# A change to a kernel

A Trainium2 kernel in raw Bass. Each change is traced through the code before it is run; then its result is given, and at the end why.

## The inputs

The reference program's inputs, by name, type and shape:

~~~text
x: float32 [4, 2048, 512]
ctx_1024: float32 [4, 154, 512]
g_xattn: float32 [1]
g_ffn: float32 [1]
L0_xattn_Wq: float32 [512, 512]
L0_xattn_Wk: float32 [512, 512]
L0_xattn_Wv: float32 [512, 512]
L0_xattn_Wo: float32 [512, 512]
L0_ffn_W_r: float32 [512, 512]
L0_ffn_W_k: float32 [512, 512]
L0_ffn_W_v: float32 [512, 512]
L0_ffn_mu_r: float32 [512]
L0_ffn_mu_k: float32 [512]
~~~

## The kernel

This version passes the check below. Parts that the changes do not touch are left out, as marked.

~~~python
from contextlib import ExitStack
import concourse.bass as bass
from concourse import mybir
F32 = mybir.dt.float32
F32R = mybir.dt.float32r
F16 = mybir.dt.float16
ALU = mybir.AluOpType
ACT = mybir.ActivationFunctionType
AX = mybir.AxisListType
HI, LO = 0, 1
PRODUCTS = ((HI, HI), (HI, LO), (LO, HI))
def flamingo_block(nc, x, ctx_columns, g_xattn, g_ffn, Wq, Wk, Wv, Wo, W_r, W_k, W_v, mu_r, mu_k, out):
    B, T, D = x.shape
    H = 16
    DH = D // H
    P = 128
    C = D // P
    G = H // 4
    N = 512
    TT = N // P
    BLOCKS = B * T // N
    PER_BATCH = T // N
    S = 154
    TAIL = 32
    OVER = P + TAIL - S
    SCALE = float(DH) ** -0.5
    EPS = 1e-5
    assert D == C * P == 512 and DH == 32 and C == G == TT and P < S <= P + TAIL and T % N == 0 and B == 4
# ... lines 29 to 31 left out
    kt_scratch = nc.dram_tensor("kt_scratch", [P, 2, G, B * TAIL], F32, kind="Internal").ap()
    v_scratch = nc.dram_tensor("v_scratch", [B, P, 2, D], F16, kind="Internal").ap()
    vt_scratch = nc.dram_tensor("vt_scratch", [B, TAIL, 2, D], F16, kind="Internal").ap()
    with ExitStack() as ctx:
# ... lines 36 to 56 left out
        buf4 = sb("buf4", [P, 2, C, N], F32R)
        k_all = sb("k_all", [P, G, S], F32R)
        k_low = sb("k_low", [P, G, P], F32R)
        k_tail = sb("k_tail", [P, 2, G, 4, TAIL], F32R)
        v_main = sb("v_main", [P, 2, D], F16)
        v_tail = sb("v_tail", [P, 2, G, 4, TAIL], F16)
# ... lines 63 to 68 left out
        mm = sb("mm", [P, TT, P], F32)
# ... lines 70 to 95 left out
        s_bank = [psum(f"s_bank{n}") for n in range(4)]
        o_bank, d_bank = psum("o_bank"), psum("d_bank")
        g_bank = [psum(f"g_bank{n}") for n in range(2)]
# ... lines 99 to 126 left out
        xT_done, xT_hi, xT_lo = sem("xT_done"), sem("xT_hi"), sem("xT_lo")
        q_done, q_hi, q_copied, q_lo = sem("q_done"), sem("q_hi"), sem("q_copied"), sem("q_lo")
        max_done = sem("max_done")
        reduced = sem("reduced")
        mT_done, mT_ready = sem("mT_done"), sem("mT_ready")
        scores_done = sem("scores_done")
        p_hi, p_full, p_lo = sem("p_hi"), sem("p_full"), sem("p_lo")
        av_done = sem("av_done")
        d_turned, recip_ready, recip_spread, attn32_ready = (
            sem(n) for n in ("d_turned", "recip_ready", "recip_spread", "attn32_ready"))
        attn_hi, attn_lo = sem("attn_hi"), sem("attn_lo")
        wo_done, x1_ready = sem("wo_done"), sem("x1_ready")
        x2_done, x2_ready = sem("x2_done"), sem("x2_ready")
        x2_first, carry_ready = sem("x2_first"), sem("carry_ready")
        diff_ready = sem("diff_ready")
        xn2_last, x2_half = sem("xn2_last"), sem("x2_half")
        diff_last = [sem("diff_last01"), sem("diff_last23")]
        xk_mixed, xk_hi = sem("xk_mixed"), sem("xk_hi")
        xr_mixed, xr_hi = sem("xr_mixed"), sem("xr_hi")
        xk_lo, xr_lo = sem("xk_lo"), sem("xr_lo")
        k_done, k2_ready, k2_hi, k2_lo = (sem(n) for n in ("k_done", "k2_ready", "k2_hi", "k2_lo"))
        relu_ready = [sem("relu01_ready"), sem("relu23_ready")]
        out_last = sem("out_last")
# ... lines 150 to 157 stand in the diff
        xk_bank = [(o_bank, d_bank)[c % 2] for c in range(C)]
        xr_bank = [d_bank, d_bank, o_bank, d_bank]
        K_BANK = R_BANK = V_BANK = WO_BANK = [g_bank[n] for n in (0, 1, 0, 1)]
        K_END = g_bank + s_bank[0:2]
        R_END = s_bank[2:4] + g_bank
        V_END = s_bank
        V3_END = s_bank[2]
        Q_BANK = [g_bank[n] for n in (1, 0, 1, 0)]
        K_LOADS, V_LOADS = 7, 5
        early = ((Wk, buf1, buf1_loaded), (Wq, WqT, WqT_loaded), (Wv, buf2, buf2_loaded))
        late = ((Wo, WoT, WoT_loaded), (W_k, WkT2, WkT2_loaded), (W_r, WrT, WrT_loaded), (W_v, WvT2, WvT2_loaded))
        weights = early + late
        gate_of = {len(early): gate[:, 2:3], len(weights) - 1: gate[:, 3:4]}
        EARLY_UNITS, ALL_UNITS = C * len(early), C * len(weights)
        def late_units(n):
            return range(EARLY_UNITS + (2, 6, 11)[n], EARLY_UNITS + (6, 11, 16)[n])
        ctx_loaded_at, ctx_parts = (buf3_loaded, xnT_loaded), (buf3, xnT)
        TILES, FIRST_TILE = (2, 3), (0, 2)
        KV = [(0, "k", g) for g in range(G)] + [(0, "v", m) for m in range(2)] + [
# ... lines 177 to 183 stand in the diff
        def kv_place(u, part):
            item, kind, n = KV[u]
            if kind == "v":
                return v_stage(n)[:, part, :]
            return buf4[:, part, n, 0:2 * P] if item == 0 else k_stage[:, n % 2, part, :]
        def kv_product(u):
            return kv_bank[u][:, 0:P * TILES[KV[u][0]]] if KV[u][1] == "k" else kv_bank[u][:, :]
        def w_part(u, part):
            return weights[u // C][1][:, part, u % C, :]
        def w_loaded(u):
            return weights[u // C][2][:, u % C, :]
        block = ctx.enter_context(nc.Block())
        def wait_relu(eng, i, c):
            eng.wait_ge(relu_ready[c // 2], 2 * i + c % 2 + 1)
        def later(eng, semaphore, value):
            if not isinstance(value, int) or value > 0:
                eng.wait_ge(semaphore, value)
        @block.sync
        def _(sp):
            def load_weight(u, signal):
                sp.dma_start(w_loaded(u), weights[u // C][0][P * (u % C):P * (u % C) + P, :]).then_inc(signal, 16)
            def load_ctx(item):
                first, last = P * FIRST_TILE[item], P * (FIRST_TILE[item] + TILES[item])
                sp.dma_start(ctx_loaded_at[item][:, :, 0:last - first],
                             ctx_columns[:, first:last].rearrange("(c p) n -> p c n", p=P)).then_inc(ctx_loaded[item], 16)
            def store_first_keys():
                sp.wait_ge(kv_hi, G)
                sp.wait_ge(kv_lo, G)
                sp.dma_start(kt_scratch, buf4[:, :, :, 0:P].bitcast(F32)).then_inc(k_stored, 16)
                sp.dma_start(k_scratch[0], buf4[:, :, :, P:2 * P].bitcast(F32)).then_inc(k_stored, 16)
# ... lines 214 to 218 left out
            def store_later(n):
                u = FIRST_LATER + n
                _, kind, m = KV[u]
# ... lines 222 to 232 left out
            def load_keys(i):
                later(sp, scores_done, i * SCORE_UNITS)
                b = i // PER_BATCH
                sp.dma_start(k_all[:, :, 0:P].bitcast(F32), k_scratch[b, :, HI, :, :]).then_inc(k_loaded, 16)
                sp.dma_start(k_all[:, :, P:S].bitcast(F32), kt_scratch[:, HI, :, bass.ds(b * TAIL + OVER, S - P)]).then_inc(k_loaded, 16)
                sp.dma_start(k_low[:, :, :].bitcast(F32), k_scratch[b, :, LO, :, :]).then_inc(k_loaded, 16)
                for j in range(4):
                    rows = slice(DH * j, DH * j + DH)
                    sp.dma_start(k_tail[rows, :, :, j, :].bitcast(F32), kt_scratch[rows, :, :, bass.ds(b * TAIL, TAIL)]).then_inc(k_loaded, 16)
            def load_values(i):
                later(sp, av_done, i * G)
                b = i // PER_BATCH
                for j in range(4):
                    rows = slice(DH * j, DH * j + DH)
                    sp.dma_start(v_tail[rows, :, :, j, :], vt_scratch[b].rearrange("r s (g j d) -> r s g j d", g=G, j=4)[:, :, :, j, :]).then_inc(v_loaded, 16)
# ... lines 248 to 251 left out
            def keep_x1(i):
                later(sp, out_stored[TT - 1], 16 * i)
# ... lines 254 to 262 left out
            for col, g in enumerate((g_xattn, g_ffn)):
                sp.dma_start(gate[:, col:col + 1], g.rearrange("(a n) -> a n", a=1).to_broadcast([P, 1])).then_inc(small_loaded, 16)
            for n, m in enumerate((mu_r, mu_k)):
# ... lines 266 to 329 left out
        def _(pool):
            done = [0]
            def link(ins):
                done[0] += 1
                ins.then_inc(chain["pool"], 1)
# ... lines 335 to 339 left out
            heads = place[:, 6, :].rearrange("p (g j s) -> p g j s", g=G, j=4)
            link(nc.gpsimd.memset(place[:, 6, :], 0.0))
            link(nc.gpsimd.affine_select(out=heads, in_=heads, compare_op=ALU.not_equal, fill=-1.0,
                                         base=0, pattern=[[-1, G], [-TAIL, 4], [0, TAIL]], channel_multiplier=1))
# ... lines 344 to 360 left out
            link(nc.gpsimd.memset(mm[:, :, :], 0.0))
# ... lines 362 to 374 left out
            def first_column(i):
                later(pool, r_done, i * TT)
                later(pool, carry_ready, i)
                nc.gpsimd.tensor_tensor(x2[:, :, 0], carry[:, :], flag[:, bass.ds(i, 1)].to_broadcast([P, C]), ALU.mult).then_inc(x2_first, 1)
            def difference(i, t):
                pool.wait_ge(x2_ready, i * TT + t + 1)
# ... lines 381 to 385 left out
            def q_low(i, g):
                pool.wait_ge(q_copied, i * G + g + 1)
                nc.gpsimd.tensor_tensor(buf4[:, LO, g, :], q32[g], buf4[:, HI, g, :].bitcast(F32), ALU.subtract).then_inc(q_lo, 1)
# ... lines 389 to 391 left out
            def k2_low(i, c):
                pool.wait_ge(k2_hi, i * C + c + 1)
                nc.gpsimd.tensor_tensor(buf1[:, LO, c, :], k2[c % 2], buf1[:, HI, c, :].bitcast(F32), ALU.subtract).then_inc(k2_lo, 1)
            def attn_low(i, g):
                pool.wait_ge(attn_hi, i * G + g + 1)
                nc.gpsimd.tensor_tensor(buf3[:, LO, g, :], attn32, buf3[:, HI, g, :].bitcast(F32), ALU.subtract).then_inc(attn_lo, 1)
            def output(i, t):
# ... lines 399 to 401 left out
                rows = x1[:, t, :] if t < TT - 1 else kept
                nc.gpsimd.tensor_tensor(rows, th[t % 2], rows, ALU.add).then_inc(out_ready, 1)
# ... lines 404 to 453 left out
        def _(act):
            def high(dst, src, done):
                nc.scalar.activation(dst, src, ACT.Copy).then_inc(done, 1)
            def weight_high(u):
# ... lines 458 to 462 left out
                if u // C in gate_of:
                    act.wait_ge(dve_small, 3)
                    nc.scalar.activation(w_part(u, HI), src, ACT.Copy, scale=gate_of[u // C]).then_inc(w_hi, 1)
                else:
                    high(w_part(u, HI), src, w_hi)
            def ctx_high(item):
                act.wait_ge(ctx_loaded[item], 16)
                for m in range(TILES[item]):
                    tokens = slice(P * m, P * m + P)
                    high(ctx_parts[item][:, HI, :, tokens], ctx_loaded_at[item][:, :, tokens], ctx_hi)
            def kv_high(u):
# ... lines 474 to 477 left out
                elif (item, kind, n) == (1, "v", 0):
                    act.wait_ge(v_stored, 32)
                if (item, kind, n) == (0, "v", 0):
                    act.wait_ge(mask_ready, 1)
                    nc.scalar.activation(kv_place(u, HI), kv_product(u), ACT.Copy, scale=mask[:, :]).then_inc(kv_hi, 1)
                else:
                    high(kv_place(u, HI), kv_product(u), kv_hi)
# ... lines 485 to 496 left out
            def norm2(i, t, pre):
                if t >= 2:
                    act.wait_ge(x2_done, i * TT + t - 1)
                elif pre:
# ... lines 501 to 504 left out
            def xT_high(i, t):
                act.wait_ge(xT_done, i * TT + t + 1)
                later(act, q_done, i * G)
                high(xnT[:, HI, :, P * t:P * t + P], xT_bank[t][:, :].rearrange("p (c n) -> p c n", c=C), xT_hi)
            def q_high(i, g, loop):
# ... lines 510 to 512 left out
                high(buf4[:, HI, g, :], Q_BANK[g][:, :], q_hi)
            def q_copy(i, g, loop):
# ... lines 515 to 518 left out
                nc.scalar.activation(q32[g], Q_BANK[g][:, :], ACT.Copy).then_inc(q_copied, 1)
# ... lines 520 to 522 left out
            def k2_high(i, c):
                act.wait_ge(k2_ready, i * C + c + 1)
                high(buf1[:, HI, c, :], k2[c % 2], k2_hi)
            def k_relu(i, c):
                act.wait_ge(k_done, i * C + c + 1)
                later(act, k2_lo, i * C)
                nc.scalar.activation(k2[c], K_BANK[c][:, :], ACT.Relu).then_inc(relu_ready[0], 1)
            def exps(i, g, n):
                m = 5 * g + n
                bank = score_bank[m]
                act.wait_ge(scores_done, i * SCORE_UNITS + m + 1)
                later(act, av_done, i * G + g)
                nc.scalar.activation(pq[:, n, HI, :], bank[:, :], ACT.Exp, scale=SCALE).then_inc(p_hi, 1)
                nc.scalar.activation(bank[:, :], bank[:, :], ACT.Exp, scale=SCALE).then_inc(p_full, 1)
            def tanh_r(i, t, bank=R_BANK):
# ... lines 538 to 543 left out
                nc.scalar.activation(th[t % 2], bank[t][:, :], ACT.Tanh, scale=0.5).then_inc(th_ready, 1)
            def attn_high(i, g):
                act.wait_ge(attn32_ready, i * G + g + 1)
                high(buf3[:, HI, g, :], attn32, attn_hi)
            def x2_copy(i, t):
                act.wait_ge(x2_done, i * TT + t + 1)
                later(act, r_done, i * TT)
                dst, src = x2[:, :, 1 + P * t:1 + P * t + P], x2_bank[t][:, :].rearrange("p (c n) -> p c n", c=C)
                if t < TT - 1:
                    nc.scalar.activation(dst, src, ACT.Copy).then_inc(x2_ready, 1)
                else:
                    nc.scalar.activation(dst[:, 0:2, :], src[:, 0:2, :], ACT.Copy).then_inc(x2_half, 1)
                    nc.scalar.activation(dst[:, 2:4, :], src[:, 2:4, :], ACT.Copy).then_inc(x2_ready, 1)
            def mix_high(i, dst, c, src, mixed_ready, hi_ready):
                act.wait_ge(mixed_ready, i * C + c + 1)
                high(dst[:, HI, c, :], src[c][:, :], hi_ready)
# ... lines 560 to 579 left out
            def fill_group(g):
                units = late_units(g)
                for u in units[:2]:
                    weight_high(u)
                kv_high(FIRST_LATER + 2 * g + 1)
                for u in units[2:]:
                    weight_high(u)
            def step(i, ffn, pre):
# ... lines 588 to 603 left out
                if not ffn:
                    kv_high(FIRST_LATER)
# ... lines 606 to 612 left out
                for g in range(1, G):
# ... lines 614 to 622 left out
                    if not ffn and g < 3:
                        kv_high(FIRST_LATER + 2 * g)
# ... lines 625 to 627 left out
                    elif not ffn and g < 3:
# ... lines 629 to 666 left out
        def _(dve):
# ... lines 668 to 671 left out
            def weight_low(units):
                for u in units:
                    dve.wait_ge(w_hi, u + 1)
                    if u // C in gate_of:
                        nc.vector.scalar_tensor_tensor(w_part(u, LO), w_loaded(u), gate_of[u // C], w_part(u, HI).bitcast(F32),
                                                       ALU.mult, ALU.subtract).then_inc(w_lo, 1)
                    else:
                        low(w_part(u, LO), w_loaded(u), w_part(u, HI), w_lo)
            def ctx_low(item):
                for m in range(TILES[item]):
                    parts, tokens = ctx_parts[item], slice(P * m, P * m + P)
                    dve.wait_ge(ctx_hi, FIRST_TILE[item] + m + 1)
                    low(parts[:, LO, :, tokens], ctx_loaded_at[item][:, :, tokens], parts[:, HI, :, tokens], ctx_lo)
            def kv_low_part(u):
                dve.wait_ge(kv_hi, u + 1)
                if KV[u] == (0, "v", 0):
                    nc.vector.scalar_tensor_tensor(kv_place(u, LO), kv_product(u), mask[:, :], kv_place(u, HI),
                                                   ALU.mult, ALU.subtract).then_inc(kv_lo, 1)
                elif KV[u][1] == "v":
                    nc.vector.tensor_tensor(kv_place(u, LO), kv_product(u), kv_place(u, HI), ALU.subtract).then_inc(kv_lo, 1)
                else:
                    low(kv_place(u, LO), kv_product(u), kv_place(u, HI), kv_lo)
            def moments(which, i, t, src):
                nc.vector.bn_stats(stats[:, which, t, :], src).then_inc(bn_ready[which], 1)
                dve.wait_ge(bn_ready[which], i * TT + t + 1)
                nc.vector.tensor_scalar(nm[:, which, t:t + 1], stats[:, which, t, 1:2], stats[:, which, t, 4:5], -0.5,
                                        ALU.add, ALU.mult).then_inc(mean_ready[which], 1)
                nc.vector.bn_aggr(mv[:, which, t, :], stats[:, which, t, :]).then_inc(mean_ready[which], 1)
            def moments1(i, t):
                dve.wait_ge(xa_loaded[t], 16 * (i + 1))
                moments(0, i, t, xa[:, t, :])
            ctx_low(0)
            weight_low(range(C))
            for t in range(TT):
                kv_low_part(t)
                moments1(0, t)
            dve.wait_ge(tails_ready, 1)
            nc.vector.reduce_max(mask[:, :], tail_rows[:, :], AX.X).then_inc(mask_ready, 1)
            weight_low(range(C, 2 * C))
            def xT_low(i, t):
                dve.wait_ge(xT_hi, i * TT + t + 1)
# ... lines 713 to 727 stand in the diff
                nc.vector.tensor_tensor(pq[:, n, LO, :], score_bank[5 * g + n][:, :], pq[:, n, HI, :], ALU.subtract).then_inc(p_lo, 1)
            def attend(i, g):
                n = i * G + g + 1
                dve.wait_ge(av_done, n)
                if g:
                    dve.wait_ge(attn_lo, i * G + g)
                else:
                    later(dve, xr_mixed, i * C)
                nc.vector.transpose(attn32, d_bank[:, :]).then_inc(d_turned, 1)
                dve.wait_ge(d_turned, n)
                nc.vector.reciprocal(recip[:, :], attn32.rearrange("p (q r) -> p q r", r=32)[:, :, 0]).then_inc(recip_ready, 1)
                dve.wait_ge(recip_ready, n)
                nc.vector.transpose(attn32, recip[:, :, None].to_broadcast([P, N // 32, 32])).then_inc(recip_spread, 1)
                dve.wait_ge(recip_spread, n)
                nc.vector.tensor_tensor(attn32, o_bank[:, :], attn32, ALU.mult).then_inc(attn32_ready, 1)
            def k_relu(i, c, bank=K_BANK):
                dve.wait_ge(k_done, i * C + c + 1)
                dve.wait_ge(k2_lo, i * C + c - 1)
                nc.vector.tensor_scalar(k2[c % 2], bank[c][:, :], 0.0, None, ALU.max).then_inc(relu_ready[1], 1)
            def gated(i, t, bank):
                dve.wait_ge(th_ready, i * TT + t + 1)
                dve.wait_ge(v_done, i * TT + t + 1)
                nc.vector.scalar_tensor_tensor(th[t % 2], th[t % 2], 1.0, bank[:, :], ALU.add, ALU.mult).then_inc(u_ready, 1)
# ... lines 751 to 762 left out
            def difference_last(i, half):
# ... lines 764 to 766 left out
                else:
                    dve.wait_ge(x2_ready, (i + 1) * TT)
# ... lines 769 to 771 left out
            def keep_carry(i):
                dve.wait_ge(x2_ready, (i + 1) * TT)
# ... lines 774 to 780 left out
                nc.vector.scalar_tensor_tensor(xk_bank[c][:, :], diff[:, c, :], mu[:, 1, c:c + 1], x2[:, c, 0:N], ALU.mult, ALU.add).then_inc(xk_mixed, 1)
            def mix_r(i, c, queries=True):
                if c == 0:
                    dve.wait_ge(xk_lo, (i + 1) * C)
                elif c != 2:
                    dve.wait_ge(xr_lo, i * C + (c + 1) // 2)
                elif queries:
                    dve.wait_ge(mT_ready, i + 2)
                nc.vector.scalar_tensor_tensor(xr_bank[c][:, :], diff[:, c, :], mu[:, 0, c:c + 1], x2[:, c, 0:N], ALU.mult, ALU.add).then_inc(xr_mixed, 1)
            def mix_low(i, dst, c, src, hi_ready, lo_ready):
                dve.wait_ge(hi_ready, i * C + c + 1)
                low(dst[:, LO, c, :], src[c][:, :], dst[:, HI, c, :], lo_ready)
            def xr_low(i, c):
                mix_low(i, buf2, c, xr_bank, xr_hi, xr_lo)
            def xk_low(i, c):
                mix_low(i, buf3, c, xk_bank, xk_hi, xk_lo)
            for t in range(TT):
                xT_low(0, t)
            nc.vector.memset(recip[:, :], 0.0).then_inc(u_ready, 1)
            dve.wait_ge(gates_ready, 1)
            nc.vector.tensor_scalar(gate[:, 2:3], gate_tanh[:, 0:1], 1.0, None, ALU.mult).then_inc(dve_small, 1)
            nc.vector.tensor_scalar(gate[:, 3:4], gate_tanh[:, 1:2], 0.5, None, ALU.mult).then_inc(dve_small, 1)
# ... lines 803 to 809 stand in the diff
            kv_low_part(G)
            def fill_group(g):
                units = late_units(g)
                weight_low(units[:2])
# ... lines 814 to 825 stand in the diff
                    xr_low(i - 1, 0)
                    mix_r(i - 1, 1)
                    mix_r(i - 1, 2)
                    xr_low(i - 1, 1)
                    mix_r(i - 1, 3)
                    xr_low(i - 1, 2)
                    k_relu(i - 1, 2)
                p_low(i, 0, 0)
                if ffn:
                    xr_low(i - 1, 3)
                p_low(i, 0, 1)
                p_low(i, 0, 2)
                p_low(i, 0, 3)
                if not ffn:
                    kv_low_part(FIRST_LATER)
                p_low(i, 0, 4)
                if ffn:
                    k_relu(i - 1, 3)
                if not ffn:
                    fill_group(0)
                if pre:
                    moments1(i + 1, 0)
                    moments1(i + 1, 1)
                for g in range(1, G):
# ... lines 850 to 854 left out
                    if not ffn and g == 3:
                        kv_low_part(KV_UNITS - 1)
                    if pre and g == 3:
                        xT_low(i + 1, 0)
                    p_low(i, g, 2)
                    p_low(i, g, 3)
                    if not ffn and g < 3:
                        kv_low_part(FIRST_LATER + 2 * g)
                    p_low(i, g, 4)
                    if ffn and g != 2:
                        gated(i - 1, g - 1, V_BANK[g - 1])
                    if not ffn and g < 3:
                        fill_group(g)
                    if pre and g == 1:
                        moments1(i + 1, 2)
                        moments1(i + 1, 3)
                if pre:
                    for t in range(1, TT):
                        xT_low(i + 1, t)
                attend(i, G - 1)
                if pre:
                    reduce_max(i + 1, 0)
# ... lines 877 to 887 stand in the diff
                difference_last(i, 0)
                mix_k(i, 0)
                difference_last(i, 1)
                mix_k(i, 1)
                xk_low(i, 0)
                if ffn:
                    gated(i - 1, TT - 1, V_BANK[TT - 1] if pre else V3_END)
                xk_low(i, 1)
                mix_k(i, 2)
                mix_k(i, 3)
                xk_low(i, 2)
                xk_low(i, 3)
                keep_carry(i)
            step(0, False, True)
            with dve.Fori(1, BLOCKS - 1) as i:
                step(i, True, True)
            step(BLOCKS - 1, True, False)
            last = BLOCKS - 1
            mix_r(last, 0)
            xr_low(last, 0)
            mix_r(last, 1)
            mix_r(last, 2, False)
            xr_low(last, 1)
            mix_r(last, 3)
# ... lines 912 to 915 left out
            for t in range(TT):
                gated(last, t, V_END[t])
            dve.wait_ge(x1_kept, 16 * BLOCKS)
            dve.wait_ge(u_ready, BLOCKS * TT + 1)
            nc.vector.tensor_tensor(kept, th[1], kept, ALU.add).then_inc(out_last, 1)
        @block.tensor
        def _(pe):
            def product(dst, stationary, moving, chunks, before=None):
                for c in range(chunks):
                    if before:
                        before(c)
                    for n, (s, m) in enumerate(PRODUCTS):
                        ins = nc.tensor.matmul(dst, stationary(s, c), moving(m, c), start=(c, n) == (0, 0),
                                               stop=(c, n) == (chunks - 1, len(PRODUCTS) - 1))
                return ins
            def transposed(dst, tiles):
                for n, tile in enumerate(tiles):
                    ins = nc.tensor.transpose(dst[:, P * n:P * n + P], tile, ident[:, :])
                return ins
            def cols(n):
                return slice(P * n, P * n + P)
            def rows(j):
# ... lines 938 to 943 stand in the diff
                    pe.wait_ge(kv_lo, 1)
                elif u == G:
# ... lines 946 to 953 stand in the diff
                            (lambda c: pe.wait_ge(w_lo, c + 1)) if u == 0 else None).then_inc(kv_done, 1)
                else:
                    product(kv_product(u), lambda s, c: ctx_parts[item][:, s, c, cols(n)], lambda m, c: buf2[:, m, c, :], C).then_inc(kv_done, 1)
            for u in range(G):
                keys_or_values(u)
            def xT(i, t, loop):
                pe.wait_ge(xn1_ready, i * TT + t + 1)
                if loop and t == 0:
                    pe.wait_ge(attn32_ready, i * G - 1)
                elif loop:
# ... lines 964 to 982 stand in the diff
                product(Q_BANK[g][:, :], lambda s, c: WqT[:, s, c, cols(g)], lambda m, c: xnT[:, m, c, :], C,
                        before).then_inc(q_done, 1)
            def maxima_transposed(i):
                pe.wait_ge(reduced, (i + 1) * MAX_UNITS)
                later(pe, x2_ready, i * TT - 1)
                transposed(mT_bank, [mm[:, t, :] for t in range(TT)]).then_inc(mT_done, 1)
            def head_scores(i, g):
                if g:
                    pe.wait_ge(p_lo, i * SCORE_UNITS + 5 * g)
                pe.wait_ge(q_lo, i * G + g + 1)
                for k, (s, q) in enumerate(PRODUCTS):
                    for j in range(4):
                        keys = k_all[rows(j), g, 0:P] if s == HI else k_low[rows(j), g, :]
                        nc.tensor.matmul(s_bank[j][:, :], keys, buf4[rows(j), q, g, :], start=k == 0, stop=False)
                if g == 0:
                    pe.wait_ge(mT_ready, i + 1)
                for j in range(4):
                    nc.tensor.matmul(s_bank[j][:, :], negsel[rows(j), g, DH * j:DH * j + 1].to_broadcast([DH, P]), mT[rows(j), :],
                                     start=False, stop=True).then_inc(scores_done, 1)
            def tail_scores(i, g):
                pe.wait_ge(p_lo, i * SCORE_UNITS + 5 * g + 1)
                for k, (s, q) in enumerate(PRODUCTS):
                    nc.tensor.matmul(s_bank[0][:, :], k_tail[:, s, g, :, :].rearrange("p j s -> p (j s)"), buf4[:, q, g, :],
                                     start=k == 0, stop=False)
                nc.tensor.matmul(s_bank[0][:, :], negsel[:, g, :], mT[:, :], start=False, stop=True).then_inc(scores_done, 1)
            def values(i, g, pre):
                pe.wait_ge(p_lo, i * SCORE_UNITS + 5 * g + 5)
                later(pe, attn32_ready, i * G + g)
                if g == 0:
                    pe.wait_ge(v_loaded, 16 * V_LOADS * (i + 1))
                    later(pe, x2_ready, i * TT)
                elif g == G - 1 and pre:
                    pe.wait_ge(xT_lo, (i + 1) * TT + 1)
                for n in range(2):
                    for k, (s, q) in enumerate(PRODUCTS):
                        for j in range(4):
                            v = v_main[:, s, DH * (4 * g + j):DH * (4 * g + j + 1)] if n == 0 else v_tail[:, s, g, j, :]
                            nc.tensor.matmul(o_bank[rows(j), :], v, pq[:, 4 if n else j, q, :],
                                             start=(n, k) == (0, 0), stop=(n, k) == (1, 2))
                for n in range(2):
                    for q in (HI, LO):
                        for j in range(4):
                            one = ones_main[:, :] if n == 0 else ones_tail[:, j, :]
                            ins = nc.tensor.matmul(d_bank[rows(j), :], one, pq[:, 4 if n else j, q, :],
                                                   start=(n, q) == (0, HI), stop=(n, q) == (1, LO))
                ins.then_inc(av_done, 1)
            def project(i, t, pre, before=None):
                def whole(c):
                    if before:
                        before(c)
                    if t == 0:
                        pe.wait_ge(attn_lo, i * G + c + 1)
                if t >= 2:
                    pe.wait_ge(x1_ready, i * TT + t - 1)
                elif pre:
                    pe.wait_ge(q_copied, (i + 1) * G + t + 2)
                elif t == 0:
                    pe.wait_ge(u_ready, i * TT)
# ... lines 1041 to 1055 stand in the diff
                    pe.wait_ge(q_copied, (i + 1) * G + 4)
                elif columns != (0, 1) and queries:
                    wait_relu(pe, i, columns[0] - 2)
                for e in range(C):
                    if before:
                        before(e)
                    pe.wait_ge(xk_lo, i * C + e + 1)
                    for c in columns:
                        if e == 0 and c == 1 and queries:
                            pe.wait_ge(u_ready, i * TT + 1)
                        for n, (s, m) in enumerate(PRODUCTS):
                            ins = nc.tensor.matmul(bank[c][:, :], WkT2[:, s, e, cols(c)], buf3[:, m, e, :],
                                                   start=(e, n) == (0, 0), stop=(e, n) == (C - 1, len(PRODUCTS) - 1))
                        if e == C - 1:
                            ins.then_inc(k_done, 1)
            def ffn_r(i, t):
                if t < 2:
                    wait_relu(pe, i, t + 2)
                else:
                    pe.wait_ge(u_ready, i * TT + t)
                r_product(i, t, R_BANK[t])
            def r_product(i, t, bank):
                product(bank[:, :], lambda s, c: buf2[:, s, c, cols(t)], lambda m, c: WrT[:, m, c, :], C,
                        (lambda c: pe.wait_ge(xr_lo, i * C + c + 1)) if t == 0 else None).then_inc(r_done, 1)
            def ffn_v(i, t, beside=None):
                if t == TT - 1:
                    pe.wait_ge(x1_ready, (i + 2) * TT)
                else:
                    pe.wait_ge(th_ready, i * TT + t + 1)
                v_product(i, t, V_BANK[t], beside)
            def v_product(i, t, bank, before=None):
                if t == 0:
                    pe.wait_ge(k2_lo, (i + 1) * C)
                product(bank[:, :], lambda s, c: buf1[:, s, c, cols(t)], lambda m, c: WvT2[:, m, c, :], C, before).then_inc(v_done, 1)
            def at(chunk, what):
                return lambda c: what() if c == chunk else None
            xT(0, 0, False)
            pe.wait_ge(kv_lo, G)
            for t in range(1, TT):
                xT(0, t, False)
            pe.wait_ge(w_lo, 2 * C)
            pe.wait_ge(xT_lo, TT)
            query(0, 0, False)
# ... lines 1099 to 1115 stand in the diff
                    ffn_k(i - 1, (3,))
                else:
                    keys_or_values(FIRST_LATER)
                tail_scores(i, 0)
                if ffn:
                    ffn_r(i - 1, 0)
                else:
                    keys_or_values(FIRST_LATER + 1)
                values(i, 0, pre)
                head_scores(i, 1)
                if ffn:
                    ffn_r(i - 1, 1)
                else:
                    keys_or_values(FIRST_LATER + 2)
                tail_scores(i, 1)
                if ffn:
                    ffn_v(i - 1, 0)
                else:
                    keys_or_values(FIRST_LATER + 3)
                values(i, 1, pre)
                head_scores(i, 2)
                if ffn:
                    ffn_v(i - 1, 1)
                else:
                    keys_or_values(FIRST_LATER + 4)
# ... lines 1141 to 1143 left out
                else:
                    keys_or_values(FIRST_LATER + 5)
# ... lines 1146 to 1149 left out
                elif ffn:
                    ffn_v(i - 1, 2)
                else:
                    keys_or_values(KV_UNITS - 1)
                if pre:
                    xT(i + 1, 0, True)
                tail_scores(i, 3)
                if ffn and pre:
                    ffn_v(i - 1, 2)
                if pre:
                    for t in range(1, TT):
                        xT(i + 1, t, True)
                values(i, 3, pre)
                if not ffn:
                    pe.wait_ge(w_lo, ALL_UNITS)
                    pe.wait_ge(kv_lo, KV_UNITS)
                if pre:
                    pe.wait_ge(xT_lo, (i + 2) * TT)
                    if ffn:
                        pe.wait_ge(th_ready, i * TT)
                    query(i + 1, 0, True)
                    if ffn:
                        pe.wait_ge(u_ready, i * TT)
                    query(i + 1, 1, True, at(2, lambda: maxima(i + 1, 0)))
                    pe.wait_ge(q_copied, (i + 1) * G + 1)
# ... lines 1175 to 1181 stand in the diff
                    pe.wait_ge(x1_ready, i * TT + 3)
                    query(i + 1, 3, True, at(3, lambda: x2_transposed(i, 2)))
# ... lines 1184 to 1198 stand in the diff
            step(BLOCKS - 1, True, False)
            pe.wait_ge(x1_ready, BLOCKS * TT)
            ffn_k(BLOCKS - 1, (0, 1), queries=False)
            for c in (2, 3):
                ffn_k(BLOCKS - 1, (c,), queries=False, bank=K_END)
            for t in range(TT):
                if t == 0:
                    pe.wait_ge(u_ready, (BLOCKS - 1) * TT + 1)
                elif t >= 2:
                    wait_relu(pe, BLOCKS - 1, t - 2)
                r_product(BLOCKS - 1, t, R_END[t])
            for t in range(TT):
                if t < 2:
                    wait_relu(pe, BLOCKS - 1, t + 2)
                else:
                    pe.wait_ge(th_ready, (BLOCKS - 1) * TT + t - 1)
                v_product(BLOCKS - 1, t, V_END[t])
NAMES = ("x", "ctx_1024", "g_xattn", "g_ffn", "L0_xattn_Wq", "L0_xattn_Wk", "L0_xattn_Wv", "L0_xattn_Wo",
         "L0_ffn_W_r", "L0_ffn_W_k", "L0_ffn_W_v", "L0_ffn_mu_r", "L0_ffn_mu_k")
def kernel(**inputs):
    import numpy as np
    import concourse.bacc as bacc
# ... lines 1221 to 1223 left out
    for name in NAMES:
# ... lines 1225 to 1227 left out
        elif name == "ctx_1024":
# ... lines 1229 to 1235 left out
~~~

## The check

Each version is built for the chip and then run in the instruction-level simulator with its race detector on. The run must end, and the outputs must be finite and agree with the reference within bounds. A version can fail by a data race, a semaphore race, a deadlock, NaN or inf, wrong values, a read of memory that it has not written, or a refusal by the build. The simulator fills memory that was never written with NaN and refuses most reads of bytes that still belong to an earlier tile.

## Change 1, to the kernel above

~~~diff
--- before.py
+++ after.py
@@ -150,8 +150,11 @@
         r_done, th_ready, v_done, u_ready, out_ready = (sem(n) for n in ("r_done", "th_ready", "v_done", "u_ready", "out_ready"))
         SCORE_UNITS = G * 5
         score_bank = [s_bank[n % 4] for _ in range(G) for n in range(5)]
-        ROUNDS = [[(g, t) for t in range(3)] for g in range(3)] + [[(g, 3) for g in range(3)], [(3, t) for t in range(3)], [(3, 3)]]
-        MAX_UNITS = 4 * len(ROUNDS)
+        ROUNDS = [(g, range(TT)) for g in range(3)] + [(3, range(3)), (3, range(3, TT))]
+        SHARED, ALONE = ((0, 2), (1, 3)), ((0,), (1,), (2,), (3,))
+        ROUND_UNITS = [SHARED + ALONE if len(tiles) == TT else ALONE for _, tiles in ROUNDS]
+        FIRST_UNIT = [sum(len(units) for units in ROUND_UNITS[:r]) for r in range(len(ROUNDS) + 1)]
+        MAX_UNITS = FIRST_UNIT[-1]
         xT_bank = [d_bank, s_bank[1], s_bank[2], s_bank[3]]
         x2_bank = [(o_bank, d_bank)[t % 2] for t in range(TT)]
         mT_bank = o_bank
@@ -177,7 +180,7 @@
             (1, "k", 0), (1, "k", 1), (1, "v", 0), (1, "k", 2), (1, "v", 1), (1, "k", 3), (1, "v", 2)]
         KV_UNITS, FIRST_LATER = len(KV), G + 2
         LATER_STORES = [16 * (B - 1) if kind == "k" else 16 for _, kind, _ in KV[G + 2:]]
-        kv_bank = s_bank[0:3] + s_bank[0:1] + [o_bank, d_bank] + [g_bank[n % 2] for n in range(7)]
+        kv_bank = s_bank[0:3] + s_bank[0:1] + [g_bank[(n + 1) % 2] for n in range(9)]
         k_stage = place[:, 0:3, :].rearrange("p a n -> p (a n)").bitcast(F32R).rearrange("p (h s n) -> p h s n", h=2, s=2)
         def v_stage(m):
             return place[:, (4, 7, 6)[m], :].bitcast(F16).rearrange("p (s n) -> p s n", s=2)
@@ -713,15 +716,18 @@
                 cols = slice(P * t, P * t + P)
                 src = xT_bank[t][:, :].rearrange("p (c n) -> p c n", c=C)
                 nc.vector.tensor_tensor(xnT[:, LO, :, cols], src, xnT[:, HI, :, cols].bitcast(F32), ALU.subtract).then_inc(xT_lo, 1)
-            def reduce_max(i, r, heads=range(4)):
-                (g, t), pairs = ROUNDS[r][0], len(ROUNDS[r])
-                for j in heads:
-                    if r == j == 0:
+            def reduce_max(i, r):
+                g, tiles = ROUNDS[r]
+                for n, heads in enumerate(ROUND_UNITS[r]):
+                    if r == n == 0:
                         later(dve, mT_done, i)
-                    dve.wait_ge(max_done, i * MAX_UNITS + 4 * r + j + 1)
-                    scores = s_bank[j][:, 0:S * pairs].rearrange("p (n s) -> p n s", n=pairs)
-                    column = TAIL * j + g
-                    maxima = mm[:, t:t + pairs, column] if ROUNDS[r][-1][1] > t else mm[:, t, column:column + pairs]
+                    dve.wait_ge(max_done, i * MAX_UNITS + FIRST_UNIT[r] + n + 1)
+                    if len(heads) == 2:
+                        bank, pairs, maxima = (o_bank, d_bank)[n], 2, mm[:, TT - 1, TAIL * n + g:P:2 * TAIL]
+                    else:
+                        first, pairs = tiles[0], min(len(tiles), 3)
+                        bank, maxima = s_bank[heads[0]], mm[:, first:first + pairs, TAIL * heads[0] + g]
+                    scores = bank[:, 0:S * pairs].rearrange("p (n s) -> p n s", n=pairs)
                     nc.vector.reduce_max(maxima, scores, AX.X).then_inc(reduced, 1)
             def p_low(i, g, n):
                 dve.wait_ge(p_full, i * SCORE_UNITS + 5 * g + n + 1)
@@ -803,7 +809,7 @@
             dve.wait_ge(dve_small, 3)
             dve.wait_ge(consts_ready, 1)
             dve.wait_ge(small_loaded, 64)
-            for r in range(4):
+            for r in range(3):
                 reduce_max(0, r)
                 if r < 3:
                     weight_low(range(2 * C + 2 * r, 2 * C + 2 * r + 2))
@@ -814,12 +820,12 @@
                 kv_low_part(FIRST_LATER + 2 * g + 1)
                 weight_low(units[2:])
             def step(i, ffn, pre):
+                reduce_max(i, 3)
+                if ffn:
+                    mix_r(i - 1, 0)
+                else:
+                    kv_low_part(G + 1)
                 reduce_max(i, 4)
-                if ffn:
-                    mix_r(i - 1, 0)
-                else:
-                    kv_low_part(G + 1)
-                reduce_max(i, 5)
                 if not ffn:
                     ctx_low(1)
                 if ffn:
@@ -877,11 +883,7 @@
                     reduce_max(i + 1, 1)
                     reduce_max(i + 1, 2)
                 residual(i, 0, pre)
-                if pre:
-                    reduce_max(i + 1, 3, (0, 1))
                 residual(i, 1, pre)
-                if pre:
-                    reduce_max(i + 1, 3, (2, 3))
                 residual(i, 2, pre)
                 residual(i, 3, pre)
                 norm2_last(i)
@@ -938,6 +940,8 @@
                 return slice(DH * j, DH * j + DH)
             def keys_or_values(u):
                 item, kind, n = KV[u]
+                if u in (G, G + 1):
+                    pe.wait_ge(q_copied, u - 1)
                 if u == 0:
                     pe.wait_ge(ctx_lo, TILES[0])
                 elif u == 3:
@@ -946,8 +950,7 @@
                     pe.wait_ge(w_lo, 3 * C)
                 elif u == FIRST_LATER:
                     pe.wait_ge(ctx_lo, TILES[0] + TILES[1])
-                    pe.wait_ge(q_copied, G)
-                elif u > FIRST_LATER + 1:
+                if u >= FIRST_LATER:
                     pe.wait_ge(kv_lo, u - 1)
                 if kind == "k":
                     product(kv_product(u), lambda s, c: buf1[:, s, c, cols(n)], lambda m, c: ctx_parts[item][:, m, c, 0:P * TILES[item]], C,
@@ -964,19 +967,35 @@
                     pe.wait_ge(p_lo, i * SCORE_UNITS - 4 + t)
                 transposed(xT_bank[t], [xa[:, t, cols(c)] for c in range(C)]).then_inc(xT_done, 1)
             def maxima(i, r):
+                g, tiles = ROUNDS[r]
                 if r == 0:
                     pe.wait_ge(k_loaded, 16 * K_LOADS * (i + 1))
                     later(pe, p_lo, i * SCORE_UNITS)
+                    later(pe, attn32_ready, i * G)
                     pe.wait_ge(xT_lo, (i + 1) * TT)
                 else:
-                    pe.wait_ge(reduced, i * MAX_UNITS + 4 * r)
-                pe.wait_ge(q_hi, i * G + ROUNDS[r][-1][0] + 1)
-                for n, (g, t) in enumerate(ROUNDS[r]):
-                    for j in range(4):
-                        ins = nc.tensor.matmul(s_bank[j][:, S * n:S * n + S], buf4[rows(j), HI, g, cols(t)], k_all[rows(j), g, :],
-                                               start=True, stop=True)
-                        if n == len(ROUNDS[r]) - 1:
-                            ins.then_inc(max_done, 1)
+                    pe.wait_ge(reduced, i * MAX_UNITS + FIRST_UNIT[r])
+                pe.wait_ge(q_hi, i * G + g + 1)
+                def unit(t, j, bank, n):
+                    return nc.tensor.matmul(bank[:, S * n:S * n + S], buf4[rows(j), HI, g, cols(t)], k_all[rows(j), g, :],
+                                            start=True, stop=True)
+                if len(tiles) < TT:
+                    for n, t in enumerate(tiles):
+                        for j in range(4):
+                            ins = unit(t, j, s_bank[j], n)
+                            if n == len(tiles) - 1:
+                                ins.then_inc(max_done, 1)
+                    return
+                for j in range(4):
+                    unit(0, j, s_bank[j], 0)
+                unit(3, 0, o_bank, 0)
+                unit(3, 1, d_bank, 0)
+                for j in (2, 3, 0, 1):
+                    unit(1, j, s_bank[j], 1)
+                unit(3, 2, o_bank, 1).then_inc(max_done, 1)
+                unit(3, 3, d_bank, 1).then_inc(max_done, 1)
+                for j in range(4):
+                    unit(2, j, s_bank[j], 2).then_inc(max_done, 1)
             def query(i, g, loop, before=None):
                 if not loop:
                     later(pe, q_copied, g - 1)
@@ -1041,15 +1060,17 @@
                 else:
                     pe.wait_ge(th_ready, i * TT)
                 product(WO_BANK[t][:, :], lambda s, c: buf3[:, s, c, cols(t)], lambda m, c: WoT[:, m, c, :], C, whole).then_inc(wo_done, 1)
-            def x2_transposed(i, t):
+            def x2_transposed(i, t, pre=True):
                 if t < TT - 1:
                     pe.wait_ge(xn2_ready, i * (TT - 1) + t + 1)
                 else:
                     pe.wait_ge(xn2_last, i + 1)
-                if t < 2:
+                if t >= 2:
+                    pe.wait_ge(x2_ready, i * TT + t - 1)
+                elif pre:
+                    pe.wait_ge(reduced, (i + 1) * MAX_UNITS + FIRST_UNIT[3])
+                else:
                     pe.wait_ge(attn32_ready, (i + 1) * G)
-                else:
-                    pe.wait_ge(x2_ready, i * TT + t - 1)
                 transposed(x2_bank[t], [xn2[t % 2][:, cols(c)] for c in range(C)]).then_inc(x2_done, 1)
             def ffn_k(i, columns, queries=True, before=None, bank=K_BANK):
                 if columns == (0, 1) and queries:
@@ -1099,17 +1120,16 @@
             query(0, 1, False, at(1, lambda: maxima(0, 0)))
             query(0, 2, False, at(1, lambda: maxima(0, 1)))
             query(0, 3, False, at(1, lambda: maxima(0, 2)))
+            keys_or_values(G)
             maxima(0, 3)
-            keys_or_values(G)
-            maxima(0, 4)
             def step(i, ffn, pre):
                 if ffn:
                     ffn_k(i - 1, (0, 1))
-                    maxima(i, 5)
+                    maxima(i, 4)
                     ffn_k(i - 1, (2,), before=at(2, lambda: maxima_transposed(i)))
                 else:
                     keys_or_values(G + 1)
-                    maxima(i, 5)
+                    maxima(i, 4)
                     maxima_transposed(i)
                 head_scores(i, 0)
                 if ffn:
@@ -1175,7 +1195,7 @@
                     query(i + 1, 2, True, at(3, lambda: maxima(i + 1, 1)))
                     project(i, 0, pre, at(3, lambda: maxima(i + 1, 2)))
                     project(i, 1, pre)
-                    project(i, 2, pre, at(0, lambda: maxima(i + 1, 3)))
+                    project(i, 2, pre)
                     x2_transposed(i, 0)
                     project(i, 3, pre)
                     x2_transposed(i, 1)
@@ -1184,15 +1204,15 @@
                     x2_transposed(i, 3)
                     if ffn:
                         ffn_v(i - 1, 3)
-                    maxima(i + 1, 4)
+                    maxima(i + 1, 3)
                 else:
                     ffn_r(i - 1, 3)
                     for t in range(3):
                         project(i, t, pre)
-                    x2_transposed(i, 0)
+                    x2_transposed(i, 0, pre)
                     project(i, 3, pre)
-                    x2_transposed(i, 1)
-                    v_product(i - 1, 3, V3_END, lambda c: x2_transposed(i, c) if c >= 2 else None)
+                    x2_transposed(i, 1, pre)
+                    v_product(i - 1, 3, V3_END, lambda c: x2_transposed(i, c, pre) if c >= 2 else None)
             step(0, False, True)
             with pe.Fori(1, BLOCKS - 1) as i:
                 step(i, True, True)
~~~

### Trace

1. Hunks in order.
 - `ROUNDS`/`MAX_UNITS`: five rounds with a table of reduction units.
 - `kv_bank`: units 4 and 5 leave `o_bank`/`d_bank`; units 4 to 12 alternate in `g_bank`.
 - `reduce_max`: new slices of `mm`; reads `o_bank`/`d_bank` as well as `s_bank`.
 - DVE prologue and `step`: rounds 0–2 early, rounds 3 and 4 in the next step; two split calls between residuals are removed.
 - `keys_or_values`: waits on `q_copied` and `kv_lo`.
 - `maxima`: new order, two extra banks, new wait on `attn32_ready`.
 - `x2_transposed`: waits on `reduced` when `pre`.
 - PE prologue and `step`: `keys_or_values(G)` before `maxima(0, 3)`; calls renumbered.

2. Counts. `ROUND_UNITS` has lengths 6, 6, 6, 4, 4, so `FIRST_UNIT` is 0, 6, 12, 18, 22, 26 and `MAX_UNITS` is 26. Increments of `max_done` in a full round: o_bank, d_bank, then four from `unit(2, j, ...)`, six in all, in the order in which `SHARED + ALONE` is reduced. Rounds 3 and 4 give four each. TensorE matmuls complete in program order, so unit n waits for its own producer, and the last matmul to each bank carries the increment: o_bank's last is `unit(3, 2)`, s_bank[j]'s last is `unit(2, j)`. The counts agree.

3. Shapes and coverage. A full round puts tiles 0, 1, 2 of head j at columns 0, 154, 308 of s_bank[j]: 462 of 512. Tile 3 goes to o_bank (heads 0, 2) and d_bank (heads 1, 3), 308 columns each. The output `mm[:, TT - 1, TAIL * n + g:P:2 * TAIL]` with g = 1, n = 1 is columns 33 and 97, heads 1 and 3, in bank order. The alone units write `mm[:, 0:3, 32j + g]`. Round 3 writes the same three tiles for g = 3; round 4 has first 3, pairs 1 and writes tile 3. All 64 maxima are written once. VectorE has one PSUM input, which is legal.

4. Does `start=True` on several column ranges of one bank destroy a neighbour? The Trainium skill's PSUM page says that `first_mm` clears bits over the bank but not data. Every product here is a single matmul with start and stop, so nothing accumulates across. Closed.

5. Do different row tiles write one bank at once? The page warns that such writes collide. o_bank takes row group 0 (`unit(3, 0)`), then row group 2 (`unit(3, 2)`). Between them the queue holds `for j in (2, 3, 0, 1): unit(1, j, ...)`. `unit(1, 0)` uses row group 0 again, so it cannot stream there until `unit(3, 0)` has left those rows. The TensorE page says that matmuls start and end in program order, so `unit(3, 2)` starts behind `unit(1, 0)`, thus behind the stream of `unit(3, 0)`. d_bank is alike: `unit(1, 1)` lies between rows 1 and 3. Only the last cycles of drain are not excluded by this argument, and `unit(1, 0)` itself takes 154 columns while `unit(3, 2)` also waits for `unit(1, 2)`. The spacing holds on this reading.

6. Who else holds o_bank and d_bank when round 0 writes them? Block 0: d_bank held `xT(0, 0)`, closed by `wait_ge(xT_lo, TT)`. Units 4 and 5 no longer use these banks. Block i+1: `values(i, 3)` wrote both and `attend(i, 3)` reads both; `later(pe, attn32_ready, i * G)` with i+1 requires 4(i+1), the final read of o_bank, and the earlier `transpose(attn32, d_bank)` precedes it through `d_turned`. Closed for first, middle and last block.

7. After round 2, who writes o_bank and d_bank? `x2_transposed(i, 0)` and `(i, 1)` wait `reduced` ≥ 26(i+1) + 18, that is rounds 0–2 wholly read. In the last step `pre` is False, no maxima follow, and the wait is `attn32_ready`; the three calls pass `pre`. t = 2, 3 wait on `x2_ready`, as before. `maxima_transposed` needs all 26. Closed.

8. s_bank reuse: round r > 0 waits `FIRST_UNIT[r]`, so all previous units are reduced. Round 0 waits `p_lo` 20i and `xT_lo`. For block 0, `wait_ge(kv_lo, G)` covers units 0–3. Closed.

9. `kv_bank` against `Q_BANK` = g1, g0, g1, g0. Unit 4 is g1 and waits `q_copied` ≥ 3, so query 2 is evacuated. Unit 5 is g0 and waits 4, so query 3 is. Unit 6 (g1) waits `kv_lo` ≥ 5, unit 4 read; unit 7 (g0) waits 6; unit 12 (g1) waits 11, unit 10 read. The removed `q_copied` G at unit 6 is implied by unit 5's wait. After that, `wait_ge(kv_lo, KV_UNITS)` precedes query(1, 0). `KV` has 4 + 2 + 7 = 13 units and the list has 4 + 9. Closed.

10. Deadlock in block 0? PE: query 3 with round 2, unit 4, round 3, unit 5, round 4. DVE: rounds 0–2 with weight units 8–13 between, `kv_low_part(4)`, round 3, `kv_low_part(5)`, round 4. Unit 4 needs `w_lo` 12, reached after round 1's weights. Round 3 needs `reduced` 18. Round 4 needs 22, and DVE passes `kv_low_part(5)` since unit 5 is issued before round 4. This is consistent, provided that ACT copies query 2 before awaiting unit 4 and query 3 before unit 5; its prologue is left out.

11. Deadlock in the loop? `maxima(i+1, 0)` now waits for `attend(i, 3)`, which DVE issues after the last `xT_low` and before `reduce_max(i+1, 0)`. `attend` needs `av_done` from `values(i, 3)`, earlier on PE, and `attn_lo` for g = 2 from ACT and Pool. If ACT put `q_high(i+1, 1)` ahead of `attn_high(i, 2)` a cycle would follow; those lines are left out, though group 2's attend is placed inside the g loop. Rounds 1 and 2 need `q_hi` 2 and 3 of the block; round 3 needs 4, after query(i+1, 3). `project(i, 2)` needs residual 0, which follows round 2; round 2 sits within `project(i, 0)`. At the next step DVE does round 3, `mix_r`, round 4, while PE, which issued round 3 at the end of the prior step, does `ffn_k(0, 1)`, round 4; `ffn_k` needs `xk_lo`, finished in the prior step. No cycle in the printed lines.

12. Does `mix_r(i, 0)` writing d_bank before round 4 hurt? Rounds 3 and 4 use only s_bank, and the d_bank maxima were read by the same DVE queue and counted before `x2_transposed`. Closed.

13. Weighing: every count, bank handover and index closes. The riskiest new access is two row tiles sharing o_bank and d_bank in one round, closed by the `(2, 3, 0, 1)` spacing and TensorE order; next comes the unseen ACT order for `q_copied`. The forecast is a pass, with a bank conflict or a deadlock as the residue.

Verdict before the run: it passes the check (chance of passing: 77 in 100).

### Result

The version failed with a data race.

~~~text
PsumBankConflict: PSUM bank conflict (core 0): PE WRITE(o_bank) and the earlier PE WRITE(o_bank) both use PSUM bank 4, partitions 0-31, and nothing orders them: the earlier instruction is PE instruction #84 and engine PE is only synchronized with PE instructions through #76. PSUM collision: two Tensor Engine matmuls from different row tiles (stationary operands at SBUF partitions 0 and 64, tiling mode 32x128) write the same PSUM bank quadrant (partitions 0-127 and 0-127) without ordering. The PE array runs different row tiles of one tiling mode concurrently; on trn2 this is NRT error 1004 (PSUM_COLLISION) at 4 or more fp32 columns per matmul and silently wrong sums at 1-2 columns.
Prior Instruction I-2658 :  PE Matmult out=[dt.float32@o_bank_set:[[512, 128], [1, 154]]] in=[dt.float32r@k_all_set:[[616, 32], [1, 154]], dt.float32r@buf4_set+384:[[4096, 32], [1, 128]]] start_tensor_calc=True stop_tensor_calc=True tile_size=(32, 128) tile_position=(0, 0) 
Current Instruction I-2664 :  PE Matmult out=[dt.float32@o_bank_set+154:[[512, 128], [1, 154]]] in=[dt.float32r@k_all_set+39424:[[616, 32], [1, 154]], dt.float32r@buf4_set+262528:[[4096, 32], [1, 128]]] start_tensor_calc=True stop_tensor_calc=True tile_size=(32, 128) tile_position=(64, 0)  update:S[max_done]++1
~~~

## Trying a fix

Step 5 closed this pair wrongly. Prior I-2658, PE instruction #84, reads buf4 at +384 and partition 0: `unit(3, 0, o_bank, 0)`. Current I-2664, at partition 64 and output offset 154, is `unit(3, 2, o_bank, 1)`. PE is synchronized only through #76, so five matmuls lie between them but no wait. Queue order and spacing do not order different row tiles of one tiling mode writing one bank quadrant. The change set this off by putting heads 0 and 2 in o_bank; heads 1 and 3 in d_bank repeat it. A repair that keeps the shared banks must put the first head's completion before the second head's write. An own semaphore raised by `unit(3, 1, d_bank, 0)` covers both banks, since matmuls complete in order, and leaves the `max_done` counts alone. Across rounds the `reduced` wait already orders the tiles.

~~~diff
--- before.py
+++ after.py
@@ -128,4 +128,5 @@
         q_done, q_hi, q_copied, q_lo = sem("q_done"), sem("q_hi"), sem("q_copied"), sem("q_lo")
         max_done = sem("max_done")
+        shared_first = sem("shared_first")
         reduced = sem("reduced")
         mT_done, mT_ready = sem("mT_done"), sem("mT_ready")
@@ -990,7 +991,8 @@
                     unit(0, j, s_bank[j], 0)
                 unit(3, 0, o_bank, 0)
-                unit(3, 1, d_bank, 0)
+                unit(3, 1, d_bank, 0).then_inc(shared_first, 1)
                 for j in (2, 3, 0, 1):
                     unit(1, j, s_bank[j], 1)
+                pe.wait_ge(shared_first, i * 3 + r + 1)
                 unit(3, 2, o_bank, 1).then_inc(max_done, 1)
                 unit(3, 3, d_bank, 1).then_inc(max_done, 1)
~~~

Rounds 0 to 2 each raise `shared_first` once, so block i, round r waits for 3i + r + 1, already issued on the same queue. That orders both bank pairs and cannot deadlock by itself; the next increment follows the wait. The risks are the number of semaphores in use and a second fault hidden behind this early stop, such as the left-out ACT order against the new `q_copied` and `attn32_ready` waits. A pass is more likely than not. Chance of passing: 82 in 100.

The patched version passed the check.

The run confirms that completion of `unit(3, 1, d_bank, 0)`, awaited before `unit(3, 2, o_bank, 1)`, supplies the missing order in o_bank and d_bank; the patched version was not run on a chip. It cures the fault and keeps the shared banks. It gives up issuing the second heads and the `unit(2, j, ...)` products before that completion. Separate increments on `unit(3, 0, ...)` and `unit(3, 1, ...)`, each awaited before its own bank's second head, would serve too.

## Why change 1 failed

The deciding rule is in the message and the Trainium skill's PSUM page: different row tiles must not write one bank at the same time, and software must order them. Before the change, `maxima` wrote only head j into `s_bank[j]`.

Overlapping writes would harm a chip. Whether these two overlap there is not shown: the message reports that nothing orders them, and neither version was run on a chip.

The trace in hindsight. Step 5 went wrong. It found the exact pair, cited the warning, and then accepted "The spacing holds on this reading". It assumed that an intervening `unit(1, 0)` on row group 0 counts as ordering, while admitting that the last cycles of drain were not excluded. The PSUM page asks software to synchronize row tiles; queue distance is no synchronization. Step 13 repeats the error when it calls every bank handover closed and the shared o_bank and d_bank "closed by the `(2, 3, 0, 1)` spacing".

The printed code shows the lack: after `pe.wait_ge(q_hi, i * G + g + 1)`, a full round issues all its matmuls with no further wait. The patched version adds one there.

Step 5 let the d_bank pair pass on the same argument; the patched version's one wait orders that pair too. Step 2 used program order only to match semaphore counts, which stands.

To carry over. When a change lets matmuls from different row tiles of one tiling mode write the same PSUM bank and 32-partition quadrant, look for a wait that puts the first write's completion before the second write; queue order and interposed matmuls do not satisfy the checker.
